# A change to a kernel

A Trainium2 kernel in Tile for eight cores. Each change is traced through the code before it is run; then its result is given, and at the end why.

## The inputs

From the reference program:

~~~python
kernel_name = 'mk_xattn_seq_d1_seqx_r4_dbc7b7'
~~~

The reference program's inputs, by name, type and shape, before any split over the cores:

~~~text
x: bfloat16 [16, 128, 320]
ctx_2048: bfloat16 [16, 128, 512]
L0_xattn_to_q_w: bfloat16 [320, 320]
L0_xattn_to_k_w: bfloat16 [512, 320]
L0_xattn_to_v_w: bfloat16 [512, 320]
L0_xattn_to_k_object_w: bfloat16 [512, 320]
L0_xattn_to_v_object_w: bfloat16 [512, 320]
L0_xattn_to_k_others_w: bfloat16 [512, 320]
L0_xattn_to_v_others_w: bfloat16 [512, 320]
L0_xattn_to_k_ip_w: bfloat16 [512, 320]
L0_xattn_to_v_ip_w: bfloat16 [512, 320]
L0_xattn_to_out_w: bfloat16 [320, 320]
L0_xattn_to_out_b: bfloat16 [320]
~~~

## The kernel

This version passes the check below.

~~~python
import concourse.bass as bass
from concourse import mybir
from concourse.libnrt import (
    PhysicalAddress,
    get_dma_mask_from_physical,
    logical_to_physical_core_id,
)
BF = mybir.dt.bfloat16
F32 = mybir.dt.float32
I32 = mybir.dt.int32
U32 = mybir.dt.uint32
AF = mybir.ActivationFunctionType
ALU = mybir.AluOpType
AX = mybir.AxisListType
ET = mybir.EngineType
ALL = [list(range(8))]
MESH = ("core_a", "core_b", "hbm")
SAFE = 64.0
LO = [0, 77, 120, 124, 128]
SMALL = ["L0_xattn_to_k_object_w", "L0_xattn_to_k_others_w",
         "L0_xattn_to_v_object_w", "L0_xattn_to_v_others_w"]
def _tiles():
    out = []
    for g in (0, 1):
        out.append([[(j, 2 * g + ii, e, 8 * j + 2 * (2 * g + ii) + e, 4 * j + 2 * ii + e)
                     for j in (0, 1) for e in (0, 1)] for ii in (0, 1)])
    out.append([[(2, 2 + ii, e, 16 + 2 * ii + e, 2 * ii + e) for e in (0, 1)] for ii in (0, 1)])
    return out
TILES = _tiles()
def input_shard_spec():
    spec = {"x": (MESH, None, None)}
    for n in SMALL:
        spec[n] = (None, MESH)
    return spec
def kernel(tc, ins, outs):
    nc = tc.nc
    out = outs[0]
    x, ctx = ins["x"], ins["ctx_2048"]
    W = {k: ins["L0_xattn_" + k] for k in
         ("to_q_w", "to_k_w", "to_v_w", "to_k_ip_w", "to_v_ip_w", "to_out_w", "to_out_b")}
    with tc.manual_schedule(), \
            tc.tile_pool(name="c", bufs=1) as cp, tc.tile_pool(name="w", bufs=4) as wp, \
            tc.tile_pool(name="zs", bufs=4, space=bass.MemoryType.PSUM) as zs, \
            tc.tile_pool(name="zo", bufs=2, space=bass.MemoryType.PSUM) as zo, \
            tc.tile_pool(name="zm", bufs=2, space=bass.MemoryType.PSUM) as zm:
        T = lambda name, shape, dt=BF: cp.tile([128] + shape, dt, name=name)
        S = lambda shape, dt=F32: zs.tile([128] + shape, dt, tag="s", name="s")
        O = lambda shape, dt=F32: zo.tile([128] + shape, dt, tag="o", name="o")
        M = lambda shape, dt=F32: zm.tile([128] + shape, dt, tag="m", name="m")
        ctxs = T("ctxs", [512])
        nc.scalar.dma_start(out=ctxs[:], in_=ctx[:, 77:85, :])
        wsm = T("wsm", [4, 4, 40])
        for m, n in enumerate(SMALL):
            [nc.sync, nc.scalar][m % 2].dma_start(out=wsm[:, m], in_=ins[n].rearrange("(p j) d -> p j d", j=4))
        pid = nc.sync.partition_id()
        ct = T("ct", [2, 512])
        nc.sync.dma_start(out=ct[:], in_=ctx[bass.ds(pid * 2, 2), :, :].rearrange("b t c -> t b c"))
        xs = T("xs", [2, 320])
        nc.scalar.dma_start(out=xs[:], in_=x.rearrange("b t c -> t b c"))
        wq = cp.tile([80, 4, 320], BF, name="wq")
        nc.scalar.dma_start(out=wq[:], in_=W["to_q_w"].rearrange("(p j) d -> p j d", j=4))
        wkt, wki, wvt, wvi = [T(n, [4, 320]) for n in ("to_k_w", "to_k_ip_w", "to_v_w", "to_v_ip_w")]
        def loadw(t, name):
            nc.sync.dma_start(out=t[:], in_=W[name].rearrange("(p j) d -> p j d", j=4))
        loadw(wkt, "to_k_w")
        loadw(wki, "to_k_ip_w")
        warm = T("warm", [1], F32)
        nc.gpsimd.memset(warm[:], 0.0)
        pmf = T("pmf", [128], I32)
        nc.gpsimd.iota(pmf[:], [[-1, 128]], base=0, channel_multiplier=1)
        nc.scalar.activation(warm[:], warm[:], AF.Exp)
        wz = T("wz", [512])
        nc.vector.memset(wz[:].bitcast(U32), 0)
        wps = M([512])
        def spin(n, cols=512):
            for _ in range(n):
                nc.tensor.matmul(wps[:, 0:cols], wz[:, 0:128], wz[:, 0:cols], start=True, stop=True)
        kvs = T("kvs", [2, 2, 320])
        nc.vector.memset(kvs[:].rearrange("p a b c -> p (a b c)").bitcast(U32), 0)
        ident = T("ident", [128])
        nc.vector.tensor_scalar(ident[:], pmf[:], 0, None, op0=ALU.is_equal)
        pidx = pmf[:, 0:1]
        pb = T("pb", [2], I32)
        nc.vector.tensor_scalar(pb[:, 0:1], pidx, 4, None, op0=ALU.bitwise_and)
        nc.vector.tensor_scalar(pb[:, 1:2], pidx, 16, None, op0=ALU.bitwise_and)
        msk = T("msk", [4], F32)
        nc.vector.tensor_scalar(msk[:, 0:1], pb[:, 0:1], 0, None, op0=ALU.is_equal)
        nc.vector.tensor_scalar(msk[:, 1:2], pb[:, 0:1], 4, None, op0=ALU.is_equal)
        nc.vector.tensor_scalar(msk[:, 2:3], pb[:, 1:2], 0, None, op0=ALU.is_equal)
        nc.vector.tensor_scalar(msk[:, 3:4], pb[:, 1:2], 16, None, op0=ALU.is_equal)
        cti = T("cti", [4, 2, 128])
        nc.vector.memset(cti[:].rearrange("p a b c -> p (a b c)").bitcast(U32), 0)
        vb = T("vb", [2, 20, 4, 16])
        nc.vector.memset(vb[:].rearrange("p a b c d -> p (a b c d)").bitcast(U32), 0)
        on = T("on", [2, 3, 4, 128])
        nc.gpsimd.memset(on[:, :, 2, :, 64:128], 0.0)
        ot = T("ot", [2, 3, 128])
        nc.gpsimd.memset(ot[64:128, :, 2], 1.0)
        gat = T("gat", [8, 2, 320])
        ctsT = T("ctsT", [4, 128])
        ctT = T("ctT", [4, 2, 77])
        xt = cp.tile([80, 4, 2, 128], BF, name="xt")
        fidx = T("fidx", [128], I32)
        nc.gpsimd.iota(fidx[:], [[1, 128]], base=0, channel_multiplier=0)
        ones = T("ones", [128])
        nc.gpsimd.memset(ones[:], 1.0)
        si = T("si", [6], I32)
        nc.gpsimd.iota(si[:], [[-4, 6]], base=128, channel_multiplier=1)
        negT = T("negT", [2, 128])
        nc.gpsimd.memset(negT[:], 0.0)
        spin(5)
        tp = O([4, 128], BF)
        for j in range(4):
            nc.tensor.transpose(tp[:, j], ctxs[:, j::4], ident[:])
        nc.vector.tensor_copy(ctsT[:], tp[:])
        ge = T("ge", [5], F32)
        for s, lo in enumerate(LO):
            nc.vector.tensor_scalar(ge[:, s:s + 1], pidx, lo, None, op0=ALU.is_ge)
        seg = T("seg", [4], F32)
        nc.vector.tensor_tensor(seg[:], ge[:, 0:4], ge[:, 1:5], op=ALU.subtract)
        segb = T("segb", [4])
        nc.vector.tensor_copy(segb[:], seg[:])
        hp = T("hp", [129], I32)
        nc.vector.tensor_scalar(hp[:, 0:128], fidx[:], 4, None, op0=ALU.logical_shift_right)
        nc.vector.tensor_scalar(hp[:, 128:129], pidx, 4, None, op0=ALU.logical_shift_right)
        hpf = T("hpf", [1], F32)
        nc.vector.tensor_copy(hpf[:], hp[:, 128:129])
        blk = T("blk", [128])
        nc.vector.tensor_scalar(blk[:], hp[:, 0:128], hpf[:], None, op0=ALU.is_equal)
        spin(2)
        sp = O([4, 40])
        for j in range(4):
            nc.tensor.matmul(sp[:], ctsT[:, j], wsm[:, :, j], start=j == 0, stop=j == 3)
        stmp = T("stmp", [2, 40], F32)
        ssb = T("ssb", [2, 40])
        nc.vector.tensor_scalar(stmp[:], sp[:, 0::2], msk[:, 0:1], None, op0=ALU.mult)
        nc.vector.scalar_tensor_tensor(ssb[:], sp[:, 1::2], msk[:, 1:2], stmp[:],
                                       op0=ALU.mult, op1=ALU.add)
        with tc.collective(replica_groups=ALL, shared_outs=[kvs[:]], sems=1) as cc:
            tot = 0
            for w in (0, 1):
                tot += cc.remote_dma_broadcast_einops(
                    kvs[120:128, w].rearrange("q b (R d) -> q b R d", R=8), ssb[:, w],
                    remote_sem=cc.sems[0], rearrange="R (S b q) d -> S q b R d",
                    sizes={"b": 2, "q": 8})
            cc.wait_inc(cc.sems[0], tot, acquire=[kvs[:]])
        nc.vector.tensor_copy(wvt[:, 0, 0:1], ssb[:, 0, 0:1])
        loadw(wvt, "to_v_w")
        loadw(wvi, "to_v_ip_w")
        wo = T("wo", [3, 320])
        for j in (0, 1):
            nc.sync.dma_start(out=wo[64 * j:64 * j + 64, 0:2],
                              in_=W["to_out_w"][128 * j:128 * j + 128].rearrange("(g r) c -> r g c", g=2))
        nc.sync.dma_start(out=wo[0:64, 2], in_=W["to_out_w"][256:320])
        nc.sync.dma_start(out=wo[64:65, 2], in_=W["to_out_b"][:].unsqueeze(0))
        for b in (0, 1):
            xp = S([4, 128], BF)
            for j in range(4):
                nc.tensor.transpose(xp[0:80, j], xs[:, b, j::4], ident[:])
            nc.scalar.copy(xt[:, :, b], xp[0:80])
        spin(1)
        for b in (0, 1):
            tp = S([4, 128], BF)
            for j in range(4):
                nc.tensor.transpose(tp[:, j], ct[:, b, j::4], ident[:])
            nc.vector.tensor_copy(ctT[:, :, b], tp[:, :, 0:77])
            nc.scalar.copy(cti[:, :, b, 77:120], tp[:, :, 85:128])
        qT = T("qT", [3, 2, 128])
        amax = T("amax", [6], F32)
        kT = T("kT", [3, 2, 128])
        ke = [[T("ke%d%d" % (j, e), [2, 128]) for e in (0, 1)] for j in range(3)]
        for j in range(3):
            lo = min(128 * j, 192)
            qp = [O, O, M][j]([2, 128])
            for c in range(4):
                nc.tensor.matmul(qp[:], wq[:, c, lo:lo + 128], xt[:, c], start=c == 0, stop=c == 3)
            nc.scalar.copy(qT[:, j], qp[:])
            nc.vector.tensor_reduce(amax[:, j:j + 1], qT[:, j], axis=AX.XY, op=ALU.max, apply_absolute_value=True)
        sm = T("sm", [6], I32)
        nc.vector.tensor_scalar(sm[:], si[:], 31, None, op0=ALU.bitwise_and)
        ind = T("ind", [6, 128])
        for s in range(4):
            nc.vector.tensor_scalar(ind[:, :, LO[s]:LO[s + 1]],
                                    sm[:].unsqueeze(2).broadcast_to([128, 6, LO[s + 1] - LO[s]]),
                                    s, None, op0=ALU.is_equal)
        kps = [S([2, 128]) for j in range(3)]
        for w, rhs, lo_, hi_ in ((wkt, ctT[:], 0, 77), (wki, cti[:, :, :, 77:120], 77, 120)):
            for j in range(3):
                lo = min(128 * j, 192)
                for c in range(4):
                    nc.tensor.matmul(kps[j][:, :, lo_:hi_], w[:, c, lo:lo + 128], rhs[:, c],
                                     start=c == 0, stop=c == 3)
        for j in range(3):
            lo = min(128 * j, 192)
            for b in (0, 1):
                nc.tensor.matmul(kps[j][:, b, 120:128], kvs[:, 0, b, lo:lo + 128], ident[:, 120:128],
                                 start=True, stop=True)
            nc.scalar.copy(kT[:, j], kps[j][:])
            if j < 2:
                for e in (0, 1):
                    nc.vector.tensor_scalar(ke[j][e][:], kT[:, j], msk[:, 2 + e:3 + e], None, op0=ALU.mult)
        def vproj(s, b, ring, evac):
            m = 77 if s == 0 else 128
            vp = ring([20, 16])
            for c in range(4):
                nc.tensor.matmul(vp[0:m], [ctT, cti][s][:, c, b, 0:m], [wvt, wvi][s][:, c],
                                 start=c == 0, stop=c == 3)
            evac(vb[0:m, b, :, s], vp[0:m])
        steps = [(b, g) for b in (0, 1) for g in range(3)]
        pt, st = {}, {}
        osb = T("osb", [2, 320])
        def scores(n, shift):
            b, g = steps[n]
            st[n] = [S([4, 128]) for ii in (0, 1)]
            for k in range(len(TILES[g][0])):
                for ii in (0, 1):
                    j, i, e, h, slot = TILES[g][ii][k]
                    r = slice(32 * i, 32 * i + 32)
                    nc.tensor.matmul(st[n][ii][:, k], ke[j][e][r, b], qT[r, j, b], start=True, stop=not shift)
                    if shift:
                        nc.tensor.matmul(st[n][ii][:, k], ind[r, 2 * j + e], negT[r, b], start=False, stop=True)
        def expo(n):
            m = len(TILES[steps[n][1]][0])
            if n not in pt:
                pt[n] = wp.tile([128, 2, 4, 128], BF, tag="pt", name="pt")
            for ii in (0, 1):
                nc.scalar.activation(pt[n][:, ii, 0:m], st[n][ii][:, 0:m], AF.Exp, scale=0.25)
        def maxima(b):
            negm = T("negm%d" % b, [4, 8, 4])
            nc.vector.memset(negm[:], 0.0)
            for banks in TILES:
                for heads in banks:
                    sq = S([4, 128])
                    for k, (j, i, e, h, slot) in enumerate(heads):
                        r = slice(32 * i, 32 * i + 32)
                        nc.tensor.matmul(sq[:, k], qT[r, j, b], ke[j][e][r, b], start=True, stop=True)
                    n, i, t = len(heads), heads[0][1], 2 * heads[0][0]
                    for s in range(4):
                        nc.vector.tensor_reduce(negm[:, i, t:t + n, s], sq[:, 0:n, LO[s]:LO[s + 1]],
                                                axis=AX.X, op=ALU.max, negate=True)
            tp = M([128], BF)
            nc.tensor.transpose(tp[:], negm[:].rearrange("p i s t -> p (i s t)"), ident[:])
            nc.vector.tensor_copy(negT[:, b], tp[:])
        def pv(n):
            b, g = steps[n]
            m = 2 * len(TILES[g][0])
            lt = M([8, 4])
            heads = [(ii, k) + TILES[g][ii][k][3:] for ii in (0, 1) for k in range(m // 2)]
            for ii, k, h, slot in heads:
                nc.tensor.matmul(lt[:, slot], pt[n][:, ii, k], segb[:], start=True, stop=True)
            rl = wp.tile([128, 8, 4], F32, tag="rl", name="rl")
            nc.vector.reciprocal(rl[:, 0:m], lt[:, 0:m])
            o = O([8, 4, 16])
            for ii, k, h, slot in heads:
                nc.tensor.matmul(o[:, slot], pt[n][:, ii, k], vb[:, b, h], start=True, stop=True)
            nc.vector.tensor_tensor(
                on[:, b, g, :, 0:16 * m].rearrange("p s (h d) -> p h s d", d=16), o[:, 0:m],
                rl[:, 0:m].unsqueeze(3).broadcast_to([128, m, 4, 16]), op=ALU.mult)
        def comb(n):
            b, g = steps[n]
            op = M([128])
            for s in range(4):
                nc.tensor.matmul(op[:], on[:, b, g, s], ident[:], start=s == 0, stop=s == 3)
            m = 128 if g < 2 else 64
            nc.scalar.copy(ot[0:m, b, g], op[0:m])
        fp = {}
        def proj(b, g):
            if g < 0:
                fp[b] = [S([160]) for c in (0, 1)]
            for c in (0, 1):
                cs = slice(160 * c, 160 * c + 160)
                if g < 0:
                    nc.tensor.matmul(fp[b][c][:], ident[:], xs[:, b, cs], start=True, stop=False)
                    continue
                m = 128 if g < 2 else 65
                nc.tensor.matmul(fp[b][c][:], ot[0:m, b, g], wo[0:m, g, cs], start=False, stop=g == 2)
                if g == 2:
                    [nc.vector.tensor_copy, nc.scalar.copy][c](osb[:, b, cs], fp[b][c][:])
        for b in (0, 1):
            for s in (2, 3):
                nc.gpsimd.tensor_scalar(vb[96:128, b, :, s],
                                        kvs[96:128, 1, b].rearrange("p (h d) -> p h d", d=16),
                                        seg[96:128, s:s + 1], None, op0=ALU.mult)
        vproj(0, 0, O, nc.scalar.copy)
        scores(0, False)
        expo(0)
        nc.vector.tensor_reduce(amax[:, 3:6], kT[:].rearrange("p j b k -> p j (b k)"), axis=AX.X, op=ALU.max,
                                apply_absolute_value=True)
        aprod = T("aprod", [3])
        nc.vector.tensor_tensor(aprod[:], amax[:, 0:3], amax[:, 3:6], op=ALU.mult)
        for e in (0, 1):
            nc.vector.tensor_scalar(ke[2][e][:], kT[:, 2], msk[:, 2 + e:3 + e], None, op0=ALU.mult)
        scores(1, False)
        expo(1)
        vproj(1, 0, O, nc.vector.tensor_copy)
        bnd = M([8])
        nc.tensor.matmul(bnd[:, 0:3], blk[:], aprod[:], start=True, stop=True)
        ok = T("ok", [3])
        nc.vector.tensor_scalar(ok[:], bnd[:, 0:3], 4.0 * SAFE, None, op0=ALU.is_le)
        vproj(0, 1, M, nc.vector.tensor_copy)
        cnt = M([1])
        for j in range(3):
            nc.tensor.matmul(cnt[:], ones[:], ok[:, j:j + 1], start=j == 0, stop=j == 2)
        cnti = T("cnti", [1], I32)
        nc.vector.tensor_copy(cnti[:], cnt[:])
        scores(2, False)
        expo(2)
        pv(0)
        safe = nc.values_load(cnti[0:1, 0:1], engines=(ET.PE, ET.Activation, ET.DVE), min_val=0, max_val=384)
        with tc.If(safe < 384, preferred_fallthrough_block=False):
            for b in (0, 1):
                maxima(b)
            for n in range(3):
                scores(n, True)
                expo(n)
            pv(0)
        scores(3, True)
        expo(3)
        pv(1)
        scores(4, True)
        vproj(1, 1, M, nc.vector.tensor_copy)
        comb(0)
        expo(4)
        pv(2)
        scores(5, True)
        comb(1)
        expo(5)
        pv(3)
        comb(2)
        pv(4)
        for g in range(-1, 3):
            proj(0, g)
        comb(3)
        pv(5)
        proj(1, -1)
        proj(1, 0)
        comb(4)
        proj(1, 1)
        comb(5)
        proj(1, 2)
        with tc.collective(replica_groups=ALL, shared_outs=[gat[:]], sems=4) as cc:
            for arm in tc.SwitchCoreId([ET.Pool], n=128):
                rank = arm.logical % 8
                phys = lambda r: logical_to_physical_core_id(arm.logical - rank + r, arm.node_id_4)
                dst = phys(0)
                pa_ = PhysicalAddress.from_phys(dst, node_id=arm.node_id_4)
                for b in (0, 1):
                    if rank:
                        cc.remote_dma(gat[:, rank, b], osb[:, b], remote_sem=cc.sems[2 * b + rank // 4],
                                      dma_engine_mask=get_dma_mask_from_physical(phys(rank), dst),
                                      pid=pa_.pnc, routing_id=pa_.rid)
                if rank == 0:
                    cc.wait_entry_barrier(synchronizes=[gat[:]])
                    for b in (0, 1):
                        for f, ranks in enumerate((range(1, 4), range(4, 8))):
                            n = sum(bin(get_dma_mask_from_physical(phys(r), dst)).count("1") for r in ranks)
                            cc.wait_inc(cc.sems[2 * b + f], n, acquire=[gat[:, ranks[0]:ranks[-1] + 1, b]])
        ov = out[:, :, :].rearrange("(r b) t c -> b t r c", b=2)
        with tc.If(pid == 0):
            for b in (0, 1):
                nc.sync.dma_start(out=ov[b][:, 0], in_=osb[:, b])
                for lo, hi in ((1, 4), (4, 8)):
                    nc.sync.dma_start(out=ov[b][:, lo:hi], in_=gat[:, lo:hi, b])
~~~

## The check

Each version is built for the chip and then run in the instruction-level simulator with its race detector on. The run must end, and the outputs must be finite and agree with the reference within bounds. A version can fail by a data race, a semaphore race, a deadlock, NaN or inf, wrong values, a read of memory that it has not written, or a refusal by the build. The simulator fills memory that was never written with NaN and refuses most reads of bytes that still belong to an earlier tile. Tile gives a tile its slot at its first write; tiles of one tag take their slots in the order in which the code first writes them, while other ready work may be reordered; a deadlock over slots is found when the kernel is built. The race detector takes semaphore waits and drains, with what follows from them, as order. Queue order serves between TensorE's matmuls and transposes, except in the row-tile case below; on another engine it does not order a compute instruction's write after an earlier compute instruction's read, whatever the distance. It also counts as data races, when nothing orders them, two engines on one PSUM bank and 32-partition quadrant, reads included; two matmuls from different row tiles of one tiling mode into one bank and quadrant; and two Pool instructions in which different Q7 cores both read or both write the same 16 partitions, the cores being counted from each operand's start partition. A wait on an engine's compute instruction covers its earlier compute instructions. Most reads of SBUF or PSUM bytes last written under another tensor's name are refused, padding included.

## Change 1, to the kernel above

~~~diff
--- before.py
+++ after.py
@@ -199,13 +199,18 @@
             if j < 2:
                 for e in (0, 1):
                     nc.vector.tensor_scalar(ke[j][e][:], kT[:, j], msk[:, 2 + e:3 + e], None, op0=ALU.mult)
+        vp = {}
         def vproj(s, b, ring, evac):
             m = 77 if s == 0 else 128
-            vp = ring([20, 16])
+            vp[s, b] = ring([20, 16])
             for c in range(4):
-                nc.tensor.matmul(vp[0:m], [ctT, cti][s][:, c, b, 0:m], [wvt, wvi][s][:, c],
+                nc.tensor.matmul(vp[s, b][0:m], [ctT, cti][s][:, c, b, 0:m], [wvt, wvi][s][:, c],
                                  start=c == 0, stop=c == 3)
-            evac(vb[0:m, b, :, s], vp[0:m])
+            if evac is not None:
+                vevac(s, b, evac)
+        def vevac(s, b, evac):
+            m = 77 if s == 0 else 128
+            evac(vb[0:m, b, :, s], vp[s, b][0:m])
         steps = [(b, g) for b in (0, 1) for g in range(3)]
         pt, st = {}, {}
         osb = T("osb", [2, 320])
@@ -288,32 +293,33 @@
                                 apply_absolute_value=True)
         aprod = T("aprod", [3])
         nc.vector.tensor_tensor(aprod[:], amax[:, 0:3], amax[:, 3:6], op=ALU.mult)
-        for e in (0, 1):
-            nc.vector.tensor_scalar(ke[2][e][:], kT[:, 2], msk[:, 2 + e:3 + e], None, op0=ALU.mult)
         scores(1, False)
         expo(1)
-        vproj(1, 0, O, nc.vector.tensor_copy)
         bnd = M([8])
         nc.tensor.matmul(bnd[:, 0:3], blk[:], aprod[:], start=True, stop=True)
         ok = T("ok", [3])
         nc.vector.tensor_scalar(ok[:], bnd[:, 0:3], 4.0 * SAFE, None, op0=ALU.is_le)
-        vproj(0, 1, M, nc.vector.tensor_copy)
+        vproj(1, 0, O, None)
         cnt = M([1])
         for j in range(3):
             nc.tensor.matmul(cnt[:], ones[:], ok[:, j:j + 1], start=j == 0, stop=j == 2)
         cnti = T("cnti", [1], I32)
         nc.vector.tensor_copy(cnti[:], cnt[:])
-        scores(2, False)
-        expo(2)
-        pv(0)
+        for e in (0, 1):
+            nc.vector.tensor_scalar(ke[2][e][:], kT[:, 2], msk[:, 2 + e:3 + e], None, op0=ALU.mult)
+        vproj(0, 1, M, None)
         safe = nc.values_load(cnti[0:1, 0:1], engines=(ET.PE, ET.Activation, ET.DVE), min_val=0, max_val=384)
         with tc.If(safe < 384, preferred_fallthrough_block=False):
             for b in (0, 1):
                 maxima(b)
-            for n in range(3):
+            for n in (0, 1):
                 scores(n, True)
                 expo(n)
-            pv(0)
+        vevac(1, 0, nc.vector.tensor_copy)
+        scores(2, True)
+        expo(2)
+        pv(0)
+        vevac(0, 1, nc.vector.tensor_copy)
         scores(3, True)
         expo(3)
         pv(1)
~~~

### Trace

1. The hunks in diff order.
   - `vproj` now stores its PSUM tile in a dict `vp[s, b]`, and evacuates only if `evac is not None`.
   - A new `vevac(s, b, evac)` copies `vp[s, b][0:m]` into `vb[0:m, b, :, s]`.
   - The `ke[2][e]` masks move from before `scores(1, False)` to after the `cnti` copy.
   - `vproj(1, 0, O, ...)` moves after `ok` and loses its evacuation. `vproj(0, 1, M, ...)` moves after `ke[2]` and loses its evacuation. So tag "m" now goes `bnd`, `cnt`, `vp[0,1]`.
   - `scores(2, False)`, `expo(2)` and `pv(0)` before the If are removed. Inside the If the loop is `(0, 1)` and `pv(0)` is gone.
   - After the If come `vevac(1, 0)`, `scores(2, True)`, `expo(2)`, `pv(0)` and `vevac(0, 1)`.

2. Python names. `vp` is created before any call. `vproj` looks up `vevac` only when called, and the first call, `vproj(0, 0, O, nc.scalar.copy)`, follows both definitions. Keys (0,0), (1,0), (0,1) and (1,1) are distinct. The two deferred keys are (1,0) and (0,1), and the two later calls are `vevac(1, 0, ...)` and `vevac(0, 1, ...)`. `m` is recomputed the same way: 128 for s=1, 77 for s=0. The tile is 20*16*4 = 1280 bytes, inside one 2 KiB bank. Nothing is mismatched.

3. Does anything read `ke[2]` before its new place? `TILES[0]` and `TILES[1]` hold j in (0, 1), and `TILES[2]` holds j = 2. `scores(0)` has g=0 and `scores(1)` has g=1, so both read `ke[0]` and `ke[1]`, which are written in the kT loop. The first readers of `ke[2]` are `maxima(0)` inside the If and `scores(2, True)` after it. The masks are issued unconditionally before `values_load`, so they are written on both paths. Closed by program position and Tile's read-after-write tracking.

4. Who writes every part of `vb` before `pv(0)` reads it? `pv(0)` has b=0 and reads `vb[:, 0, h]`, all four s and all 128 partitions.
   - The memset covers everything.
   - s=0 rows 0..76 come from `vproj(0, 0)`.
   - s=1 comes from `vevac(1, 0, nc.vector.tensor_copy)`, now two calls before `pv(0)`.
   - s=2 and s=3 come from Pool.
   `vevac(0, 1)` writes b=1, s=0. Its first reader is `pv(3)`, where b=1, so it is in time. The old If re-ran `pv(0)`. Now `pv(0)` runs once after the If on either path, reading `pt[0]` as last written. The data is right on both paths.

5. The "o" slots, two banks. First writes in code order: `tp` 0, `sp` 1, qp0 0, qp1 1, `vp[0,0]` 0, `vp[1,0]` 1. `vp[1,0]` takes the bank that qp1 left, released by ACT's copy into `qT`, long before. It stays live across the If, and nothing in the If now uses O, since `pv(0)` left it. `o` of `pv(0)` takes bank 0, freed by the ACT copy of `vp[0,0]`. `o` of `pv(1)` takes bank 1, freed by `vevac(1, 0)`, which DVE issues before `pv(0)`'s own work. No cycle here.

6. The "m" slots, two banks, are the tight place. `wps` 0, qp2 1, `bnd` 0, `cnt` 1, `vp[0,1]` 0 after DVE's `ok` has read `bnd`. Inside the If, `maxima(0)` writes `tp = M([128], BF)`: bank 1, after the `cnti` copy has read `cnt`. `maxima(1)` needs another M tile while `vp[0,1]` still holds bank 0, whose release lies after the If. Question: does the second `tp` wait on `vevac(0, 1)`, which cannot run until the If ends? Slots come from a free pool, so the held bank is not a candidate. The first `tp` is released by `nc.vector.tensor_copy(negT[:, b], tp[:])`, which precedes `maxima(1)`. The second `tp` therefore takes bank 1 again. A strict rotation would stall, but the allocator hands out free slots. After the If, `lt` of `pv(0)` takes bank 1. The ring stays solvable with one usable bank.

7. The "s" slots, four banks. `st[0]` and `st[1]` are read by `expo(0)` and `expo(1)` before the If. `maxima` writes one `sq` at a time, each reduced by DVE. `scores(0, True)` and `scores(1, True)` take two each, and after the If `st[2]` takes two freed ones. Fewer tiles are written than before.

8. `scores(2, True)` on the safe path. Each tile does `start=True, stop=False` with `ke`, then `start=False, stop=True` with `ind[r, 2 * j + e]` and `negT[r, b]`. For g=2, j=2, so `ind` columns are 4 and 5, rows 64..127. `ind` is filled over 0..128 by the LO loop. `negT` was zeroed by `nc.gpsimd.memset(negT[:], 0.0)`, so zero is added. On the unsafe path `maxima(0)` has written `negT[:, 0]`, the shift that the old If applied to n=2. As the Trainium skill's PSUM page states, a first matmul clears the bank's written bits. Here each k pair finishes before the next k starts, and the second k writes other columns, so no half-finished sum is overwritten. Both matmuls of a pair, and both k of a bank, use the same `r`, so no two row tiles share a bank.

9. `pt` has four slots: `pt[0]` and `pt[1]` before the If, `pt[2]` at `expo(2)` after it, `pt[3]` next. `pt[4]` waits for `pv(0)`, issued earlier. In the If `expo` rewrites `pt[0]` and `pt[1]` in place, with `n in pt` true for both, and no earlier reader exists now.

10. Waits that left with removed lines. Engine order is PE: `bnd`, `vp[1,0]`, `cnt`, `vp[0,1]`; DVE: `ok`, `cnti`, `ke[2]`. `cnt` needs `ok`, which needs only `bnd`. `cnti` needs `cnt`. `vp[0,1]` needs `bnd` read. None depends on a later instruction. Two engines on one bank: the deferred copies read banks 1 of "o" and 0 of "m", whose matmuls finished earlier, and Tile orders each copy after its matmuls. The next writer of each bank waits for the tile's release.

11. Operand legality: each deferred `vevac` is a DVE copy from PSUM to bf16 SBUF, the same engine and memory types as a narrower write into SBUF permits. DVE has one PSUM input.

12. Weighing. No stale read, no missing writer and no shared bank was found. The riskiest new access is the second `tp` in `maxima` while `vp[0,1]` holds an "m" bank across the If. It is closed by the free-pool allocation and by the `negT` copy that frees the other bank. The forecast is a pass, with a build-time slot deadlock as the remaining risk.

Verdict before the run: it passes the check (chance of passing: 86 in 100).

### Result

The version deadlocked.

~~~text
concourse.bass_interp.DeadlockException: Deadlock detected!
Tile m_456 (needed by I-403, BassTileConditionalBlock from kernel.py::312) is waiting for a slot of tag 'm' (without tag= or offset=, a tile's tag is its name) of pool 'zm' (bufs=2); only 1 of that tag's slots is held (by m_386), but this control-flow block can't start until as many are free as its body uses.
If the tiles on a line above must be live at the same time, raise bufs= for their tag or give some of them another tag.
Core 0, ins I-554, InstTensorCopy from kernel.py::213 deadlocked waiting for instruction I-403, BassTileConditionalBlock from kernel.py::312 to start in instruction I-554
Core 0, ins I-557, InstMatmult from kernel.py::224 deadlocked waiting for instruction I-403, BassTileConditionalBlock from kernel.py::312 to start in instruction I-557
Core 0, ins I-557, InstMatmult from kernel.py::224 deadlocked waiting for instruction I-538, InstMatmult from kernel.py::224 to start in instruction I-557
Core 0, ins I-558, InstMatmult from kernel.py::226 deadlocked waiting for instruction I-458, InstTensorCopy from kernel.py::248 to complete in instruction I-558
Core 0, ins I-558, InstMatmult from kernel.py::226 deadlocked waiting for instruction I-557, InstMatmult from kernel.py::224 to start in instruction I-558
Core 0, ins I-558, InstMatmult from kernel.py::226 deadlocked waiting for instruction I-538, InstMatmult from kernel.py::224 to start in instruction I-558
Core 0, ins I-559, InstMatmult from kernel.py::224 deadlocked waiting for instruction I-558, InstMatmult from kernel.py::226 to start in instruction I-559
Core 0, ins I-559, InstMatmult from kernel.py::224 deadlocked waiting for instruction I-557, InstMatmult from kernel.py::224 to start in instruction I-559
Core 0, ins I-560, InstMatmult from kernel.py::226 deadlocked waiting for instruction I-458, InstTensorCopy from kernel.py::248 to complete in instruction I-560
[cut]
~~~

## Trying a fix

The build's message says that the If block (I-403) needs m_456 of tag 'm' with two slots, and cannot start until as many are free as its body uses; m_386 holds one. `maxima` makes `tp = M([128], BF)` for b = 0 and 1, so the body counts two. m_386 is the tile of `vproj(0, 1, M, None)`: its copy, `vevac(0, 1, ...)`, stands behind the If, so each waits for the other. Postponing that copy set the fault off; reuse inside the body, on which step 6 relied, cannot lower the demand at entry. The list is cut. A repair must leave the body no more "m" than one slot. Tag "o" would not do, as `vp[1, 0]` holds one of its two. Tag "s" is wholly free at entry and used there already, so `tp` goes there and both postponed copies stay.

~~~diff
--- before.py
+++ after.py
@@ -244,5 +244,5 @@
                         nc.vector.tensor_reduce(negm[:, i, t:t + n, s], sq[:, 0:n, LO[s]:LO[s + 1]],
                                                 axis=AX.X, op=ALU.max, negate=True)
-            tp = M([128], BF)
+            tp = S([128], BF)
             nc.tensor.transpose(tp[:], negm[:].rearrange("p i s t -> p (i s t)"), ident[:])
             nc.vector.tensor_copy(negT[:, b], tp[:])
~~~

The body then uses no "m" and no "o", so both held projections may stay live across it. It still needs the four "s" slots, which `expo(0)` and `expo(1)` release before it. Each `maxima` now writes six `sq` and one `tp` there, every one released by a DVE read before reuse; bf16 transposes already use that ring. What remains is a race or an order fault in the moved copies that the deadlock hid; none was found in the code. Chance of passing: 89 in 100.

The patched version passed the check.

The run confirms that the deadlock is gone; the patched version was not run on a chip. The patch cures the fault for the check and keeps both postponed copies. Inside the If, `tp` now shares the four "s" slots with `sq`. One sentence is too strong, "A repair must leave the body no more "m" than one slot": freeing the held slot serves too, by `vproj(0, 1, O, None)` or an evacuation before the If.

## Why change 1 failed

The rule that decides the case comes from the message: here the If block starts only when as many slots of tag "m" are free as its body uses, whatever is released inside the body. Before the change `vproj(0, 1, M, nc.vector.tensor_copy)` was evacuated before the If, as `cnt` and the `lt` of `pv(0)` were read there, so no M tile was held across it.

On a chip. The build stops while the instructions are being ordered, so no program exists and nothing reaches a chip.

The trace in hindsight. Step 6 went wrong. It reached the exact place and asked whether the second `tp` waits on `vevac(0, 1)`, then closed the question with "the allocator hands out free slots". It assumed without checking that slots are granted tile by tile inside the If. "The ring stays solvable with one usable bank" is therefore false.

Step 10's "None depends on a later instruction" holds for the instructions it lists, but the list leaves out the If, which depends on the later evacuation. Step 12 repeats the error of step 6 when it calls the second `tp` closed by the free-pool allocation. Step 4 miscounts in "now two calls before `pv(0)`": `vevac(1, 0)` stands three calls before it, with `scores(2, True)` and `expo(2)` between. Its conclusion that `vb` is written in time does not rest on that count.

Step 5 does hold for tag "o", because the body writes no O tile. The slot orders counted in step 5 and, up to the If, in step 6 recount correctly. The patched version leaves those orders as they were and takes the body's `tp` out of tag "m".

To carry over. When a change keeps a pool tile live across a `tc.If`, compare the slots of its tag left free with what the block's body uses as a whole. Tiles inside the body that die one after another do not lower that need to one slot here.
